# A change to a kernel

A Trainium2 kernel in raw Bass. Each change is traced through the code before it is run; then its result is given, and at the end why.

## The kernel

This version passes the check below. Parts that the changes do not touch are left out, as marked.

~~~python
from contextlib import ExitStack
import concourse.bass as bass
from concourse import mybir
ALU = mybir.AluOpType
ACT = mybir.ActivationFunctionType
F32 = mybir.dt.float32
F32R = mybir.dt.float32r
BF16 = mybir.dt.bfloat16
I32 = mybir.dt.int32
U32 = mybir.dt.uint32
AX_X = mybir.AxisListType.X
def gated_block(nc, x, ctx_in, group_prob, mask, g_xattn, g_ffn, wq, bq, wk, bk, wv, bv, wo, bo,
                ln_gamma, ln_beta, router_w, gate_up_w, down_w, sh_gate_up_w, sh_down_w, out):
    P = 128
    B, S, D = x.shape
    S2 = ctx_in.shape[1]
    KP = S2 + S2 % 2
    H, DH = 16, D // 16
    G = 4
    HG = H // G
    TPB = S // P
    NT = B * TPB
    TOK = B * S
    E, F = down_w.shape[0], down_w.shape[1]
    FS = sh_down_w.shape[0]
    FC = F // P
    TOPK = 2
    PAIRS = TOPK * NT
    SLOT_TILES = TOK * TOPK // P + E - 1
    JC = SLOT_TILES + SLOT_TILES % 2
    EPS = 1e-5
    SP = 3 * P // G
    QU = 2 * P
    QSCALE = float(DH) ** -0.5
    assert D == P and FS == P and H == G * HG and HG * KP <= 512
# ... lines 36 to 39 left out
    normed_dram = nc.dram_tensor("normed_rows", (TOK, D), F32, kind="Internal").ap()
    chosen_dram = nc.dram_tensor("chosen_rows", (TOPK * TOK + SLOT_TILES * P, D), F32, kind="Internal").ap()
    with ExitStack() as ctx:
        def sb(name, shape, dt=F32):
            return ctx.enter_context(nc.sbuf_tensor(name, shape, dt))
        attention = ExitStack()
        def at(name, shape, dt=F32):
            return attention.enter_context(nc.sbuf_tensor(name, shape, dt))
        def sem(name):
            return ctx.enter_context(nc.semaphore(name))
        quad = ctx.enter_context(nc.psum_tensor("banks0to3", [P, 4, 512], F32))
        bank = [quad[:, i, :] for i in range(4)] + \
            [ctx.enter_context(nc.psum_tensor(f"bank{i}", [P, 512], F32))[:] for i in range(4, 8)]
# ... lines 53 to 56 left out
        router_sb = sb("router_sb", [P, E])
# ... lines 58 to 64 left out
        ones = sb("ones", [P, P], BF16)
        upto = sb("upto", [P, E, E])
        iota_i = sb("iota_i", [P, P], I32)
        iota_f = sb("iota_f", [P, P])
        row_i = sb("row_i", [P, PAIRS], I32)
        row_f = sb("row_f", [P, PAIRS])
        dump_i = sb("dump_i", [P, JC], I32)
        dump_f = sb("dump_f", [P, JC])
        neghalf = sb("neghalf", [P, NT])
        z_sb = sb("z_sb", [P, NT, D])
        zT = sb("zT", [P, TOK])
        tanh_g = sb("tanh_g", [P, 2])
        xb = sb("xb", [P, NT, D])
        x1 = sb("x1", [P, NT, D])
# ... lines 79 to 117 left out
        stats2 = sb("stats2", [P, NT, 6])
        meanvar2 = sb("meanvar2", [P, NT, 2])
        veps2 = sb("veps2", [P, NT])
        rstd2 = sb("rstd2", [P, NT])
        veps3 = sb("veps3", [P, NT])
        rstd3 = sb("rstd3", [P, NT])
        rr = sb("rr", [P, NT])
        z2 = z_sb
        x2T = zT
# ... lines 127 to 131 left out
        member = sb("member", [P, NT, E], BF16)
        gap = sb("gap", [P, NT])
        egap = sb("egap", [P, NT])
        egap1 = sb("egap1", [P, NT])
        wgt = sb("wgt", [P, TOPK, NT])
        wgt_g = sb("wgt_g", [P, TOPK, NT])
# ... lines 138 to 147 left out
        slot_i = sb("slot_i", [P, PAIRS], I32)
        sj_i = sb("sj_i", [P, PAIRS], I32)
        sr_i = sb("sr_i", [P, PAIRS], I32)
        sj_f = sb("sj_f", [P, PAIRS])
        sr_f = sb("sr_f", [P, PAIRS])
        hot_rt = sb("hot_r", [P, PAIRS, P], F32R)
        hot_r = hot_rt[:]
        hot_j = sb("hot_j", [P, PAIRS, JC])
        w_hi = sb("w_hi", [P, PAIRS], F32R)
        vals = sb("vals", [P, PAIRS, 4])
        hot_v = sb("hot_v", [P, PAIRS, 4, JC], F32R)
        row_l = sb("row_l", [P, JC])
        row_li = sb("row_li", [P, JC], I32)
        used = sb("used", [P, JC])
        gidx = sb("gidx", [P, JC], I32)
        sidx = sb("sidx", [P, JC], I32)
        wslot = sb("wslot", [P, JC])
# ... lines 165 to 170 left out
        sh_hT = sb("sh_hT", [P, TOK])
        base = sb("base", [P, NT, D])
# ... lines 173 to 195 left out
        def _(sp):
# ... lines 197 to 219 left out
            sp.dma_start(shgu_sb[:], sh_gate_up_w).then_inc(s["sh_in"], 16)
            sp.dma_start(shdown_sb[:], sh_down_w).then_inc(s["sh_in"], 16)
            for e in range(E):
                sp.dma_start(gu_sb[:, e * 2 * F:(e + 1) * 2 * F], gate_up_w[e]).then_inc(s["w_in"], 16)
                sp.dma_start(down_sb[:, e * FC * D:(e + 1) * FC * D].rearrange("p (c d) -> p c d", c=FC),
                             down_w[e].rearrange("(c p) d -> p c d", p=P)).then_inc(s["w_in"], 16)
            sp.wait_ge(s["z2_s"], NT)
            sp.dma_start(normed_dram.rearrange("(t p) d -> p t d", p=P), z2[:]).then_inc(s["z2_out"], 16)
            sp.wait_ge(s["scat_s"], 16 * SLOT_TILES)
            sp.dma_start(chosen[:], chosen_dram[0:TOPK * TOK, :].rearrange("(k t p) d -> p k t d", k=TOPK, p=P))\
                .then_inc(s["chosen_s"], 16)
            sp.wait_ge(s["result_s"], 1)
            sp.dma_start(out_tiles, result[:]).then_inc(s["out_s"], 16)
            sp.wait_ge(s["out_s"], 16)
        @block.gpsimd
        def _(pool):
# ... lines 236 to 242 left out
            for b in range(B):
                half = slice(b * TPB, (b + 1) * TPB)
                pool.wait_ge(s["veps_s"], b + 1)
                pool.tensor_tensor(rstd[:, half], veps[:, half], neghalf[:, half], ALU.pow).then_inc(s["rstd_s"], 1)
            pool.wait_ge(s["ident_s"], 1)
            pool.tensor_copy(ident_r[:], ident[:]).then_inc(s["identr_s"], 1)
            pool.memset(k_stack[:, :, :, :, S2:KP].bitcast(F32), 0.0).then_inc(s["kz_s"], 1)
            pool.memset(v_pad[:], 0.0).then_inc(s["vz_s"], 1)
            pool.iota(row_i[:], [[TOK, TOPK], [P, NT]], base=0, channel_multiplier=1).then_inc(s["iota_s"], 1)
            pool.iota(dump_i[:], [[P, JC]], base=TOPK * TOK, channel_multiplier=1).then_inc(s["iota_s"], 1)
            pool.memset(ones[:], 1.0).then_inc(s["const"], 1)
            pool.memset(earlier[:], 1.0).then_inc(s["const"], 1)
            pool.memset(upto[:], 1.0).then_inc(s["const"], 1)
# ... lines 256 to 276 left out
            for t in range(NT):
# ... lines 278 to 283 left out
                if t == 1:
                    pool.wait_ge(s["bog_s"], 1)
                    pool.wait_ge(s["x_in0"], 16)
                    pool.wait_ge(s["x_in1"], 16)
                    pool.tensor_tensor(xb[:], x_sb[:], bo_g[:].rearrange("p (a d) -> p a d", a=1).to_broadcast([P, NT, D]),
                                       ALU.add).then_inc(s["xb_s"], 1)
            pool.wait_ge(s["ve2_s"], 1)
            pool.tensor_tensor(rstd2[:], veps2[:], neghalf[:], ALU.pow).then_inc(s["rs2_s"], 1)
            pool.wait_ge(s["ve3_s"], 1)
            pool.tensor_tensor(rstd3[:], veps3[:], neghalf[:], ALU.pow).then_inc(s["rs3_s"], 1)
            pool.wait_ge(s["z2_out"], 16)
            pool.wait_ge(s["list_s"], 3)
            def gather(j):
                if j >= 2:
                    pool.wait_ge(s["xgT_ps"], j - 1)
                pool.indirect_dma_start(xg[:, j % 2, :], None, normed_dram,
                                        bass.IndirectOffsetOnAxis(ap=gidx[:, j:j + 1], axis=0))\
                    .then_inc(s[f"xg_s{j % 2}"], 16)
            def scatter(j):
                pool.wait_ge(s["yy_s"], j + 1)
                pool.indirect_dma_start(chosen_dram, bass.IndirectOffsetOnAxis(ap=sidx[:, j:j + 1], axis=0),
                                        y_all[:, j, :], None).then_inc(s["scat_s"], 16)
            for j in range(SLOT_TILES):
                gather(j)
# ... lines 308 to 315 left out
            def evac(dst, src):
                return act.activation(dst, src, ACT.Copy)
            def thrice(dst, src):
                return act.activation(dst[:], src[:].rearrange("p (g a r) -> p g a r", g=G, a=1)
                                      .to_broadcast([P, G, 3, P // G]), ACT.Copy)
# ... lines 321 to 336 left out
            def q_round(n):
                for g in range(G):
                    act.wait_ge(s["q_ps"], n * G + g + 1)
                    act.activation(q_stack[:, g, n * QU:(n + 1) * QU], bank[4 + g][0:SP, 0:QU],
                                   ACT.Identity, bias=bq_sb[:, g:g + 1]).then_inc(s["qhi_s"], 1)
# ... lines 342 to 345 left out
            def exp_tile(t):
                u = t % 2
                act.wait_ge(s["shift_s"], t + 1)
                if t >= 2:
                    act.wait_ge(s["prob_s"], t - 1)
                    act.wait_ge(s["sum_s"], t - 1)
                act.activation(expd[:, u], shifted[:, u], ACT.Exp).then_inc(s["exp_s"], 1)
# ... lines 353 to 384 left out
            def silu_tile(j, u):
                act.wait_ge(s["clip_s"], j + 1)
                act.activation(silu[:, u], gate[:, u], ACT.Silu).then_inc(s["silu_s"], 1)
            def hidT_tile(j, u):
                act.wait_ge(s["hT_ps"], j + 1)
                evac(hidT[:, u], bank[6]).then_inc(s["hT_s"], 1)
            def y_tile(j, u):
                act.wait_ge(s["yy_ps"], j + 1)
                act.activation(y_all[:, bass.ds(j, 1), :].rearrange("p a d -> p (a d)"), bank[7][:, 0:D],
                               ACT.Copy, scale=wslot[:, bass.ds(j, 1)]).then_inc(s["yy_s"], 1)
# ... lines 395 to 411 left out
        def _(pe):
# ... lines 413 to 417 left out
            def rows_transposed(b):
                pe.wait_ge(s["z_s"], TPB * (b + 1))
                for t in range(TPB):
                    m = pe.transpose(bank[b][:, t * P:(t + 1) * P], z_sb[:, b * TPB + t, :], ident[:])
                m.then_inc(s["zT_ps"], 1)
# ... lines 423 to 445 left out
            def values():
                pe.wait_ge(s["v_in"], 32)
                pe.wait_ge(s["qlo_s"], G + 1)
                pe.wait_ge(s["qhi_s"], G + 1)
                for b in range(B):
                    m = pe.matmul(bank[4][0:S2, b * D:(b + 1) * D], ctxT[:, b, :], wv_sb[:], start=True, stop=True)
                m.then_inc(s["v_ps"], 1)
# ... lines 453 to 477 left out
            def attend(t):
                b, u = t // TPB, t % 2
                pe.wait_ge(s["prob_s"], t + 1)
                if t == 0:
                    pe.wait_ge(s["v_s"], B * HG)
                    pe.wait_ge(s["qlo_s"], TOK // QU * G)
                    pe.wait_ge(s["qhi_s"], TOK // QU * G)
                def turn(i):
                    k = HG * t + i
                    if k >= 2:
                        pe.wait_ge(s["pt_sb"], k - 1)
                    for g in range(G):
                        m = pe.transpose(bank[4 + i % 2][0:S2, g * P:(g + 1) * P], prob[:, u, G * g + i, :], ident[:])
                    m.then_inc(s["pt_ps"], 1)
                def weigh(i):
                    pe.wait_ge(s["pt_sb"], HG * t + i + 1)
                    if i == 0 and t >= 2:
                        pe.wait_ge(s["x1_s"], t - 1)
                    for g in range(G):
                        m = pe.matmul(bank[6 + u][32 * g:32 * g + 32, 0:P],
                                      v_pad[:, b, g, i].rearrange("p a d -> p (a d)"), probT[0:S2, u, i, g, :],
                                      start=(i == 0), stop=(i == HG - 1))
                    return m
                turn(0)
                turn(1)
                for i in range(HG):
                    m = weigh(i)
                    if i + 2 < HG:
                        turn(i + 2)
                    elif i + 2 == HG and t + 3 < NT:
                        scores(t + 3)
                m.then_inc(s["o_ps"], 1)
                pe.wait_ge(s["rwide_s"], t + 1)
                pe.transpose(bank[6 + u][:, P:2 * P], rsum_wide[:, u].rearrange("p h d -> p (h d)"), ident[:])\
                    .then_inc(s["r_ps"], 1)
            def project(t):
                pe.wait_ge(s["att_s"], t + 1)
                if t == 0:
                    pe.wait_ge(s["small_in"], 32)
                pe.matmul(bank[6 + t % 2][:, 2 * P:2 * P + D], attT[:, t % 2], wo_sb[:], start=True, stop=True).then_inc(s["y_ps"], 1)
# ... lines 518 to 524 left out
                    attend(t - 2)
                if t >= 3:
                    project(t - 3)
            for b in range(B):
                pe.wait_ge(s["z2_s"], TPB * (b + 1))
                for t in range(TPB):
                    m = pe.transpose(bank[b][:, t * P:(t + 1) * P], z2[:, b * TPB + t, :], ident[:])
                m.then_inc(s["x2_ps"], 1)
            for t in range(NT):
                if t % TPB == 0:
                    pe.wait_ge(s["x2_s"], t // TPB + 1)
                m = pe.matmul(bank[2][:, t * E:(t + 1) * E], x2T[:, t * P:(t + 1) * P], router_sb[:],
                              start=True, stop=True)
            m.then_inc(s["log_ps"], 1)
            pe.wait_ge(s["sh_in"], 32)
            pe.wait_ge(s["x2_s"], B)
            for b in range(B):
                pe.matmul(bank[b], shgu_sb[:, 0:FS], x2T[:, b * S:(b + 1) * S], start=True, stop=True)
                pe.matmul(bank[4 + b], shgu_sb[:, FS:2 * FS], x2T[:, b * S:(b + 1) * S], start=True, stop=True)\
                    .then_inc(s["shg_ps"], 1)
            pe.wait_ge(s["member_s"], 1)
            rank = bank[3][:, 0:NT * E]
            for t in range(NT - 1):
                n = NT - 1 - t
                pe.matmul(bank[3][:, (t + 1) * E:NT * E], ones[:], member[:, t:t + 1, :].to_broadcast([P, n, E]),
                          start=(t == 0), stop=False, skip_group_check=True)
            m = pe.matmul(rank, earlier[:], member[:].rearrange("p t e -> p (t e)"), start=False, stop=True,
                          skip_group_check=True)
            m.then_inc(s["rank_ps"], 1)
            for t in range(NT):
                m = pe.matmul(bank[6][:, 0:E], ones[:], member[:, t, :], start=(t == 0), stop=(t == NT - 1))
            m.then_inc(s["cnt_ps"], 1)
            pe.wait_ge(s["hotr_s"], 1)
            pe.wait_ge(s["vals_s"], 1)
            for n in range(PAIRS):
                m = pe.matmul(bank[7][:, 0:4 * JC], hot_r[:, n, :], hot_v[:, n].rearrange("p v j -> p (v j)"),
                              start=(n == 0), stop=(n == PAIRS - 1))
            m.then_inc(s["list_ps"], 1)
            for b in range(B):
                pe.wait_ge(s["shh_s"], b + 1)
                for t in range(TPB):
                    m = pe.matmul(bank[b][:, t * D:(t + 1) * D], sh_hT[:, (b * TPB + t) * P:(b * TPB + t + 1) * P],
                                  shdown_sb[:], start=True, stop=True)
                m.then_inc(s["shd_ps"], 1)
            def rows_tile(j, u, nth):
                pe.wait_ge(s[f"xg_s{u}"], nth * 16)
                if not isinstance(j, int) or j > 0:
                    pe.wait_ge(s["xgT_s"], j)
                pe.transpose(bank[0][:, 0:P], xg[:, u], ident[:]).then_inc(s["xgT_ps"], 1)
            def gate_up_tile(j, u):
                e = pe.value_load(exp_i[0:1, bass.ds(j, 1)], min_val=0, max_val=E - 1)
                pe.wait_ge(s["xgT_s"], j + 1)
                if not isinstance(j, int) or j > 1:
                    pe.wait_ge(s["hid_s"], j - 1)
                pe.matmul(bank[2 + u], xgT[:, u], gu_sb[:, bass.ds(e * (2 * F), F)], start=True, stop=True)\
                    .then_inc(s["gu_ps"], 1)
                pe.matmul(bank[4 + u], xgT[:, u], gu_sb[:, bass.ds(e * (2 * F) + F, F)], start=True, stop=True)\
                    .then_inc(s["gu_ps"], 1)
            def hidden_tile(j, u):
                pe.wait_ge(s["hid_s"], j + 1)
                if not isinstance(j, int) or j > 0:
                    pe.wait_ge(s["hT_s"], j)
                for c in range(FC):
                    m = pe.transpose(bank[6][:, c * P:(c + 1) * P], hid[:, u, c * P:(c + 1) * P], ident[:])
                m.then_inc(s["hT_ps"], 1)
            def down_tile(j, u):
                e = pe.value_load(exp_i[0:1, bass.ds(j, 1)], min_val=0, max_val=E - 1)
                pe.wait_ge(s["hT_s"], j + 1)
                if not isinstance(j, int) or j > 0:
                    pe.wait_ge(s["yy_s"], j)
                for c in range(FC):
                    m = pe.matmul(bank[7][:, 0:D], hidT[:, u, c * P:(c + 1) * P],
                                  down_sb[:, bass.ds(e * (FC * D) + c * D, D)], start=(c == 0), stop=(c == FC - 1))
                m.then_inc(s["yy_ps"], 1)
            pe.wait_ge(s["w_in"], 16 * 2 * E)
            pe.wait_ge(s["expert_s"], 1)
            pe.wait_ge(s["base_s"], NT)
            pe.wait_ge(s["list_s"], 3)
            rows_tile(0, 0, 1)
            rows_tile(1, 1, 1)
            gate_up_tile(0, 0)
            rows_tile(2, 0, 2)
            gate_up_tile(1, 1)
            hidden_tile(0, 0)
            rows_tile(3, 1, 2)
            gate_up_tile(2, 0)
            hidden_tile(1, 1)
            down_tile(0, 0)
            with pe.Fori(0, (SLOT_TILES - 5) // 2) as i:
                for v in range(2):
                    rows_tile(i * 2 + (4 + v), v % 2, i + 3)
# ... lines 616 to 627 left out
        def _(dve):
            steps = [0]
            def step(ins):
                steps[0] += 1
                ins.then_inc(s["dstep"], 1)
                dve.wait_ge(s["dstep"], steps[0])
            def layer_stats(b):
                dve.wait_ge(s[f"x_in{b}"], 16)
                tiles = range(b * TPB, (b + 1) * TPB)
                for t in tiles:
                    dve.bn_stats(stats[:, t, :], x_sb[:, t, :]).then_inc(s["stats_s"], 1)
                for t in tiles:
                    dve.wait_ge(s["stats_s"], t + 1)
                    dve.bn_aggr(meanvar[:, t, :], stats[:, t, :]).then_inc(s["mv_s"], 1)
                dve.wait_ge(s["mv_s"], TPB * (b + 1))
                half = slice(b * TPB, (b + 1) * TPB)
                dve.tensor_scalar(veps[:, half], meanvar[:, half, 1], EPS, None, ALU.add).then_inc(s["veps_s"], 1)
            def normalised(b):
                dve.wait_ge(s["rstd_s"], b + 1)
                for t in range(b * TPB, (b + 1) * TPB):
                    dve.tensor_scalar(z_sb[:, t, :], x_sb[:, t, :], meanvar[:, t, 0:1], rstd[:, t:t + 1],
                                      ALU.subtract, ALU.mult).then_inc(s["z_s"], 1)
# ... lines 650 to 678 left out
            def q_low(n):
                mid = slice(P // G, 2 * P // G)
                for g in range(G):
                    dve.wait_ge(s["qhi_s"], n * G + g + 1)
                    q_mid = q_stack[mid, g, n * QU:(n + 1) * QU]
                    dve.scalar_tensor_tensor(out=q_mid, in0=bank[4 + g][mid, 0:QU],
                                             scalar=bq_sb[mid, g:g + 1], in1=q_mid.bitcast(F32), op0=ALU.add,
                                             op1=ALU.subtract).then_inc(s["qlo_s"], 1)
            def values_padded():
                dve.wait_ge(s["v_ps"], 1)
                dve.wait_ge(s["v_in"], 32)
                dve.wait_ge(s["vz_s"], 1)
                for b in range(B):
                    for i in range(HG):
                        dve.tensor_tensor(
                            v_pad[:, b, :, i, i, :],
                            bank[4][0:S2, b * D:(b + 1) * D].rearrange("p (g i d) -> p g i d", g=G, i=HG)[:, :, i, :],
                            bv_sb[:].rearrange("p (g i d) -> p g i d", g=G, i=HG)[:, :, i, :], ALU.add)\
                            .then_inc(s["v_s"], 1)
            q_low(0)
            def soft_sum(t):
                u = t % 2
                dve.wait_ge(s["exp_s"], t + 1)
                dve.tensor_reduce(sums[:, u, :], expd[:, u], AX_X, ALU.add).then_inc(s["sum_s"], 1)
                dve.wait_ge(s["sum_s"], t + 1)
                dve.reciprocal(rsum[:, u, :], sums[:, u, :]).then_inc(s["rsum_s"], 1)
                dve.wait_ge(s["rsum_s"], t + 1)
                if t >= 2:
                    dve.wait_ge(s["r_ps"], t - 1)
                dve.tensor_copy(rsum_wide[:, u], rsum[:, u, :].rearrange("p (h a) -> p h a", a=1)
                                .to_broadcast([P, H, DH])).then_inc(s["rwide_s"], 1)
            def normalise(t):
                u = t % 2
                dve.wait_ge(s["r_sb"], t + 1)
                if t >= 2:
                    dve.wait_ge(s["y_ps"], t - 1)
                dve.tensor_tensor(attT[:, u], bank[6 + u][:, 0:P], rsumT[:, u], ALU.mult).then_inc(s["att_s"], 1)
            def residual(t):
                dve.wait_ge(s["y_ps"], t + 1)
                if t == 0:
                    dve.wait_ge(s["xb_s"], 1)
                dve.scalar_tensor_tensor(out=x1[:, t, :], in0=bank[6 + t % 2][:, 2 * P:2 * P + D], scalar=tanh_g[:, 0:1], in1=xb[:, t, :],
                                         op0=ALU.mult, op1=ALU.add).then_inc(s["x1_s"], 1)
            def stats_2(t):
                dve.wait_ge(s["x1_s"], t + 1)
                dve.bn_stats(stats2[:, t, :], x1[:, t, :]).then_inc(s["st2_s"], 1)
            score_view = quad[:, :, 0:HG * KP].rearrange("p g (i k) -> p g i k", i=HG)[:, :, :, 0:S2]
            def by_group(ap):
                return ap.rearrange("p (g i) k -> p g i k", g=G)
            for t in range(NT + 4):
                u = t % 2
                if t < NT:
                    if t == 2:
# ... lines 732 to 754 left out
                    normalise(t - 3)
                if 1 <= t < NT + 1:
                    soft_sum(t - 1)
            stats_2(NT - 1)
            for t in range(NT):
                dve.wait_ge(s["st2_s"], t + 1)
                dve.bn_aggr(meanvar2[:, t, :], stats2[:, t, :]).then_inc(s["mv2_s"], 1)
            dve.wait_ge(s["mv2_s"], NT)
            dve.tensor_scalar(veps2[:], meanvar2[:, :, 1], EPS, None, ALU.add).then_inc(s["ve2_s"], 1)
            dve.wait_ge(s["rs2_s"], 1)
            step(dve.tensor_tensor(rr[:], rstd2[:], rstd2[:], ALU.mult))
            step(dve.tensor_tensor(rr[:], rr[:], meanvar2[:, :, 1], ALU.mult))
            dve.tensor_scalar(veps3[:], rr[:], EPS, None, ALU.add).then_inc(s["ve3_s"], 1)
            dve.wait_ge(s["ve3_s"], 1)
            dve.wait_ge(s["rs3_s"], 1)
            step(dve.tensor_tensor(rr[:], rstd2[:], rstd3[:], ALU.mult))
            for t in range(NT):
                dve.tensor_scalar(z2[:, t, :], x1[:, t, :], meanvar2[:, t, 0:1], rr[:, t:t + 1],
                                  ALU.subtract, ALU.mult).then_inc(s["z2_s"], 1)
            dve.wait_ge(s["iota_s"], 4)
            dve.tensor_copy(iota_f[:], iota_i[:])
            dve.tensor_copy(row_f[:], row_i[:])
            step(dve.tensor_copy(dump_f[:], dump_i[:]))
            dve.wait_ge(s["log_ps"], 1)
            step(dve.tensor_copy(logit[:], bank[2][:, 0:NT * E].rearrange("p (t e) -> p t e", t=NT)))
            for t in range(NT):
                m = dve.max(best[:, t, :], logit[:, t, :])
# ... lines 782 to 791 left out
                                      ALU.is_equal)
            step(m)
            dve.tensor_tensor(member[:], onehot[:, 0], onehot[:, 1], ALU.add).then_inc(s["member_s"], 1)
            for b in range(B):
                dve.wait_ge(s["shg_ps"], b + 1)
                dve.tensor_scalar(sh_gate[:, b * S:(b + 1) * S], bank[b], -10.0, 10.0, ALU.max, ALU.min)\
                    .then_inc(s["shc_s"], 1)
            dve.wait_ge(s["egap_s"], 1)
            step(dve.tensor_scalar(egap1[:], egap[:], 1.0, None, ALU.add))
            step(dve.reciprocal(wgt[:, 0, :], egap1[:]))
            step(dve.tensor_tensor(wgt[:, 1, :], wgt[:, 0, :], egap[:], ALU.mult))
            step(dve.tensor_scalar(wgt_g[:], wgt[:], tanh_g[:, 1:2], None, ALU.mult))
            step(dve.tensor_copy(w_hi[:], wgt_g[:].rearrange("p k t -> p (k t)")))
            dve.wait_ge(s["cnt_ps"], 1)
            step(dve.tensor_scalar(cnt_i[:], bank[6][:, 0:E], float(P - 1), None, ALU.add))
            step(dve.tensor_scalar(tiles_i[:], cnt_i[:], 7, None, ALU.logical_shift_right))
            step(dve.tensor_copy(tiles_f[:], tiles_i[:]))
            dve.wait_ge(s["const"], 7)
            step(dve.tensor_tensor(tiles_sq[:], upto[:], tiles_f[:].rearrange("p (a e) -> p a e", a=1)
                                   .to_broadcast([P, E, E]), ALU.mult))
            step(dve.tensor_reduce(tiles_incl[:], tiles_sq[:], AX_X, ALU.add))
            step(dve.tensor_tensor(tiles_excl[:], tiles_incl[:], tiles_f[:], ALU.subtract))
            step(dve.tensor_scalar(start[:], tiles_excl[:], float(P), None, ALU.mult))
            dve.wait_ge(s["rank_ps"], 1)
            step(dve.tensor_tensor(slot_te[:], bank[3][:, 0:NT * E].rearrange("p (t e) -> p t e", t=NT),
                                   start[:].rearrange("p (a e) -> p a e", a=1).to_broadcast([P, NT, E]), ALU.add))
            for k in range(TOPK):
# ... lines 819 to 821 left out
            step(dve.tensor_copy(slot_i[:], slot_f[:]))
            dve.tensor_scalar(sj_i[:], slot_i[:], 7, None, ALU.logical_shift_right)
            step(dve.tensor_scalar(sr_i[:], slot_i[:], P - 1, None, ALU.bitwise_and))
            dve.tensor_copy(sj_f[:], sj_i[:])
            step(dve.tensor_copy(sr_f[:], sr_i[:]))
            dve.tensor_copy(vals[:, :, 0], row_f[:])
            dve.memset(vals[:, :, 1], 1.0)
            dve.tensor_copy(vals[:, :, 2], w_hi[:].bitcast(F32))
            dve.tensor_tensor(vals[:, :, 3], wgt_g[:].rearrange("p k t -> p (k t)"), w_hi[:].bitcast(F32), ALU.subtract)
            dve.tensor_tensor(hot_r, iota_f[:].rearrange("p (a r) -> p a r", a=1).to_broadcast([P, PAIRS, P]),
                              sr_f[:].rearrange("p (n a) -> p n a", a=1).to_broadcast([P, PAIRS, P]), ALU.is_equal)\
                .then_inc(s["hotr_s"], 1)
            step(dve.tensor_tensor(hot_j[:], iota_f[:, 0:JC].rearrange("p (a j) -> p a j", a=1).to_broadcast([P, PAIRS, JC]),
                                   sj_f[:].rearrange("p (n a) -> p n a", a=1).to_broadcast([P, PAIRS, JC]), ALU.is_equal))
            dve.tensor_tensor(hot_v[:], hot_j[:].rearrange("p n (a j) -> p n a j", a=1).to_broadcast([P, PAIRS, 4, JC]),
                              vals[:].rearrange("p n (v a) -> p n v a", a=1).to_broadcast([P, PAIRS, 4, JC]), ALU.mult)\
                .then_inc(s["vals_s"], 1)
            step(dve.tensor_tensor(past[:], tiles_incl[:].rearrange("p (a e) -> p a e", a=1).to_broadcast([P, JC, E]),
                                   iota_f[:, 0:JC].rearrange("p (j a) -> p j a", a=1).to_broadcast([P, JC, E]),
                                   ALU.is_le))
            step(dve.tensor_reduce(exp_f[:], past[:], AX_X, ALU.add))
            step(dve.tensor_scalar(exp_c[:], exp_f[:], float(E - 1), None, ALU.min))
            dve.tensor_copy(exp_i[:], exp_c[:]).then_inc(s["expert_s"], 1)
            dve.wait_ge(s["list_ps"], 1)
            step(dve.tensor_copy(row_l[:], bank[7][:, 0:JC]))
            dve.tensor_tensor(used[:], bank[7][:, JC:2 * JC], dump_f[:], ALU.mult)
            step(dve.tensor_copy(row_li[:], row_l[:]))
            dve.tensor_scalar(gidx[:], row_li[:], TOK - 1, None, ALU.bitwise_and).then_inc(s["list_s"], 1)
            step(dve.tensor_tensor(used[:], dump_f[:], used[:], ALU.subtract))
            dve.tensor_tensor(sidx[:], row_l[:], used[:], ALU.add).then_inc(s["list_s"], 1)
            step(dve.tensor_copy(wslot[:], bank[7][:, 2 * JC:3 * JC]))
            dve.tensor_tensor(wslot[:], bank[7][:, 3 * JC:4 * JC], wslot[:], ALU.add).then_inc(s["list_s"], 1)
            for b in range(B):
                c = slice(b * S, (b + 1) * S)
                dve.wait_ge(s["shsilu_s"], b + 1)
                dve.tensor_tensor(sh_hT[:, c], bank[4 + b], sh_silu[:, c], ALU.mult).then_inc(s["shh_s"], 1)
            for t in range(NT):
                b = t // TPB
                dve.wait_ge(s["shd_ps"], b + 1)
                dve.scalar_tensor_tensor(out=base[:, t, :], in0=bank[b][:, (t % TPB) * D:(t % TPB + 1) * D],
                                         scalar=tanh_g[:, 1:2], in1=x1[:, t, :], op0=ALU.mult, op1=ALU.add)\
                    .then_inc(s["base_s"], 1)
            def rows_copy(j, u):
                dve.wait_ge(s["xgT_ps"], j + 1)
                if not isinstance(j, int) or j > 1:
                    dve.wait_ge(s["gu_ps"], (j - 1) * 2)
                dve.tensor_scalar(xgT[:, u], bank[0][:, 0:P], col_sb[:, 0:1], col_sb[:, 1:2], ALU.mult, ALU.add)\
                    .then_inc(s["xgT_s"], 1)
            def clip_tile(j, u):
                dve.wait_ge(s["gu_ps"], j * 2 + 1)
                if not isinstance(j, int) or j > 1:
                    dve.wait_ge(s["silu_s"], j - 1)
                dve.tensor_scalar(gate[:, u], bank[2 + u], -10.0, 10.0, ALU.max, ALU.min).then_inc(s["clip_s"], 1)
            def hid_tile(j, u):
                dve.wait_ge(s["silu_s"], j + 1)
                dve.wait_ge(s["gu_ps"], j * 2 + 2)
                if not isinstance(j, int) or j > 1:
                    dve.wait_ge(s["hT_ps"], j - 1)
                dve.tensor_tensor(hid[:, u], bank[4 + u], silu[:, u], ALU.mult).then_inc(s["hid_s"], 1)
# ... lines 881 to 899 left out
_INS = ['x', 'ctx_1024', 'fside_BxSxS2_0', 'mask_BxSxS2_ik1', 'g_xattn', 'g_ffn', 'L0_xattn_wq_k', 'L0_xattn_wq_b',
# ... lines 901 to 903 left out
def kernel(**inputs):
# ... lines 905 to 910 left out
    for name in _INS:
        a = _np.ascontiguousarray(inputs[name])
        arrays[f"in_{name}_dram"] = a
        args.append(nc.dram_tensor(f"in_{name}_dram", a.shape, _mybir.dt.from_np(a.dtype), kind="ExternalInput").ap())
    shape = inputs["x"].shape
    args.append(nc.dram_tensor("out_0_dram", shape, _mybir.dt.float32, kind="ExternalOutput").ap())
# ... lines 917 to 920 left out
~~~

## The check

Each version is built for the chip and then run in the instruction-level simulator with its race detector on. The run must end, and the outputs must be finite and agree with the reference within bounds. A version can fail by a data race, a semaphore race, a deadlock, NaN or inf, wrong values, a read of memory that it has not written, or a refusal by the build. The simulator fills memory that was never written with NaN and refuses most reads of bytes that still belong to an earlier tile.

## Change 1, to the kernel above

~~~diff
--- before.py
+++ after.py
@@ -29,6 +29,7 @@
     SLOT_TILES = TOK * TOPK // P + E - 1
     JC = SLOT_TILES + SLOT_TILES % 2
     EPS = 1e-5
+    NV = 5
     SP = 3 * P // G
     QU = 2 * P
     QSCALE = float(DH) ** -0.5
@@ -66,8 +67,9 @@
         upto = sb("upto", [P, E, E])
         iota_i = sb("iota_i", [P, P], I32)
         iota_f = sb("iota_f", [P, P])
-        row_i = sb("row_i", [P, PAIRS], I32)
-        row_f = sb("row_f", [P, PAIRS])
+        iota_b = sb("iota_b", [P, P], BF16)
+        part_col = sb("part_col", [P, PAIRS], I32)
+        tile_row = sb("tile_row", [P, PAIRS], I32)
         dump_i = sb("dump_i", [P, JC], I32)
         dump_f = sb("dump_f", [P, JC])
         neghalf = sb("neghalf", [P, NT])
@@ -118,9 +120,6 @@
         stats2 = sb("stats2", [P, NT, 6])
         meanvar2 = sb("meanvar2", [P, NT, 2])
         veps2 = sb("veps2", [P, NT])
-        rstd2 = sb("rstd2", [P, NT])
-        veps3 = sb("veps3", [P, NT])
-        rstd3 = sb("rstd3", [P, NT])
         rr = sb("rr", [P, NT])
         z2 = z_sb
         x2T = zT
@@ -148,17 +147,16 @@
         slot_i = sb("slot_i", [P, PAIRS], I32)
         sj_i = sb("sj_i", [P, PAIRS], I32)
         sr_i = sb("sr_i", [P, PAIRS], I32)
-        sj_f = sb("sj_f", [P, PAIRS])
-        sr_f = sb("sr_f", [P, PAIRS])
-        hot_rt = sb("hot_r", [P, PAIRS, P], F32R)
-        hot_r = hot_rt[:]
-        hot_j = sb("hot_j", [P, PAIRS, JC])
-        w_hi = sb("w_hi", [P, PAIRS], F32R)
-        vals = sb("vals", [P, PAIRS, 4])
-        hot_v = sb("hot_v", [P, PAIRS, 4, JC], F32R)
-        row_l = sb("row_l", [P, JC])
+        sj_b = sb("sj_b", [P, PAIRS], BF16)
+        sr_b = sb("sr_b", [P, PAIRS], BF16)
+        hot_r = sb("hot_r", [P, PAIRS, P], BF16)
+        hot_j = sb("hot_j", [P, PAIRS, JC], BF16)
+        w_rest = sb("w_rest", [P, 2, PAIRS])
+        vals = sb("vals", [P, PAIRS, NV], BF16)
+        hot_v = sb("hot_v", [P, PAIRS, NV, JC], BF16)
+        lists = sb("lists", [P, NV, JC])
         row_li = sb("row_li", [P, JC], I32)
-        used = sb("used", [P, JC])
+        unused = sb("unused", [P, JC])
         gidx = sb("gidx", [P, JC], I32)
         sidx = sb("sidx", [P, JC], I32)
         wslot = sb("wslot", [P, JC])
@@ -223,8 +221,10 @@
                 sp.dma_start(gu_sb[:, e * 2 * F:(e + 1) * 2 * F], gate_up_w[e]).then_inc(s["w_in"], 16)
                 sp.dma_start(down_sb[:, e * FC * D:(e + 1) * FC * D].rearrange("p (c d) -> p c d", c=FC),
                              down_w[e].rearrange("(c p) d -> p c d", p=P)).then_inc(s["w_in"], 16)
-            sp.wait_ge(s["z2_s"], NT)
-            sp.dma_start(normed_dram.rearrange("(t p) d -> p t d", p=P), z2[:]).then_inc(s["z2_out"], 16)
+            for b in range(B):
+                half = slice(b * TPB, (b + 1) * TPB)
+                sp.wait_ge(s["z2_s"], TPB * (b + 1))
+                sp.dma_start(normed_dram.rearrange("(t p) d -> p t d", p=P)[:, half], z2[:, half]).then_inc(s["z2_out"], 16)
             sp.wait_ge(s["scat_s"], 16 * SLOT_TILES)
             sp.dma_start(chosen[:], chosen_dram[0:TOPK * TOK, :].rearrange("(k t p) d -> p k t d", k=TOPK, p=P))\
                 .then_inc(s["chosen_s"], 16)
@@ -248,8 +248,9 @@
             pool.tensor_copy(ident_r[:], ident[:]).then_inc(s["identr_s"], 1)
             pool.memset(k_stack[:, :, :, :, S2:KP].bitcast(F32), 0.0).then_inc(s["kz_s"], 1)
             pool.memset(v_pad[:], 0.0).then_inc(s["vz_s"], 1)
-            pool.iota(row_i[:], [[TOK, TOPK], [P, NT]], base=0, channel_multiplier=1).then_inc(s["iota_s"], 1)
-            pool.iota(dump_i[:], [[P, JC]], base=TOPK * TOK, channel_multiplier=1).then_inc(s["iota_s"], 1)
+            pool.iota(part_col[:], [[0, PAIRS]], base=0, channel_multiplier=1).then_inc(s["iota_s"], 1)
+            pool.iota(tile_row[:], [[TOK, TOPK], [P, NT]], base=TOPK * TOK, channel_multiplier=0).then_inc(s["iota_s"], 1)
+            pool.iota(dump_i[:], [[P, JC]], base=2 * TOPK * TOK, channel_multiplier=1).then_inc(s["iota_s"], 1)
             pool.memset(ones[:], 1.0).then_inc(s["const"], 1)
             pool.memset(earlier[:], 1.0).then_inc(s["const"], 1)
             pool.memset(upto[:], 1.0).then_inc(s["const"], 1)
@@ -287,12 +288,12 @@
                     pool.wait_ge(s["x_in1"], 16)
                     pool.tensor_tensor(xb[:], x_sb[:], bo_g[:].rearrange("p (a d) -> p a d", a=1).to_broadcast([P, NT, D]),
                                        ALU.add).then_inc(s["xb_s"], 1)
-            pool.wait_ge(s["ve2_s"], 1)
-            pool.tensor_tensor(rstd2[:], veps2[:], neghalf[:], ALU.pow).then_inc(s["rs2_s"], 1)
-            pool.wait_ge(s["ve3_s"], 1)
-            pool.tensor_tensor(rstd3[:], veps3[:], neghalf[:], ALU.pow).then_inc(s["rs3_s"], 1)
-            pool.wait_ge(s["z2_out"], 16)
-            pool.wait_ge(s["list_s"], 3)
+            for b in range(B):
+                half = slice(b * TPB, (b + 1) * TPB)
+                pool.wait_ge(s["ve2_s"], b + 1)
+                pool.tensor_tensor(rr[:, half], veps2[:, half], neghalf[:, half], ALU.pow).then_inc(s["rr_s"], 1)
+            pool.wait_ge(s["z2_out"], 16 * B)
+            pool.wait_ge(s["list_s"], 1)
             def gather(j):
                 if j >= 2:
                     pool.wait_ge(s["xgT_ps"], j - 1)
@@ -301,6 +302,8 @@
                     .then_inc(s[f"xg_s{j % 2}"], 16)
             def scatter(j):
                 pool.wait_ge(s["yy_s"], j + 1)
+                if j == 0:
+                    pool.wait_ge(s["list_s"], 2)
                 pool.indirect_dma_start(chosen_dram, bass.IndirectOffsetOnAxis(ap=sidx[:, j:j + 1], axis=0),
                                         y_all[:, j, :], None).then_inc(s["scat_s"], 16)
             for j in range(SLOT_TILES):
@@ -525,24 +528,29 @@
                     attend(t - 2)
                 if t >= 3:
                     project(t - 3)
-            for b in range(B):
+            def logits(b):
                 pe.wait_ge(s["z2_s"], TPB * (b + 1))
                 for t in range(TPB):
                     m = pe.transpose(bank[b][:, t * P:(t + 1) * P], z2[:, b * TPB + t, :], ident[:])
                 m.then_inc(s["x2_ps"], 1)
-            for t in range(NT):
-                if t % TPB == 0:
-                    pe.wait_ge(s["x2_s"], t // TPB + 1)
-                m = pe.matmul(bank[2][:, t * E:(t + 1) * E], x2T[:, t * P:(t + 1) * P], router_sb[:],
-                              start=True, stop=True)
-            m.then_inc(s["log_ps"], 1)
-            pe.wait_ge(s["sh_in"], 32)
-            pe.wait_ge(s["x2_s"], B)
-            for b in range(B):
+                pe.wait_ge(s["x2_s"], b + 1)
+                for t in range(b * TPB, (b + 1) * TPB):
+                    m = pe.matmul(bank[2][:, t * E:(t + 1) * E], x2T[:, t * P:(t + 1) * P], router_sb[:],
+                                  start=True, stop=True)
+                m.then_inc(s["log_ps"], 1)
+            def shared_up(b):
+                if b == 0:
+                    pe.wait_ge(s["sh_in"], 32)
                 pe.matmul(bank[b], shgu_sb[:, 0:FS], x2T[:, b * S:(b + 1) * S], start=True, stop=True)
                 pe.matmul(bank[4 + b], shgu_sb[:, FS:2 * FS], x2T[:, b * S:(b + 1) * S], start=True, stop=True)\
                     .then_inc(s["shg_ps"], 1)
+            logits(0)
+            shared_up(0)
+            logits(1)
             pe.wait_ge(s["member_s"], 1)
+            for t in range(NT):
+                m = pe.matmul(bank[6][:, 0:E], ones[:], member[:, t, :], start=(t == 0), stop=(t == NT - 1))
+            m.then_inc(s["cnt_ps"], 1)
             rank = bank[3][:, 0:NT * E]
             for t in range(NT - 1):
                 n = NT - 1 - t
@@ -551,19 +559,18 @@
             m = pe.matmul(rank, earlier[:], member[:].rearrange("p t e -> p (t e)"), start=False, stop=True,
                           skip_group_check=True)
             m.then_inc(s["rank_ps"], 1)
-            for t in range(NT):
-                m = pe.matmul(bank[6][:, 0:E], ones[:], member[:, t, :], start=(t == 0), stop=(t == NT - 1))
-            m.then_inc(s["cnt_ps"], 1)
-            pe.wait_ge(s["hotr_s"], 1)
+            shared_up(1)
             pe.wait_ge(s["vals_s"], 1)
             for n in range(PAIRS):
-                m = pe.matmul(bank[7][:, 0:4 * JC], hot_r[:, n, :], hot_v[:, n].rearrange("p v j -> p (v j)"),
+                m = pe.matmul(bank[7][:, 0:NV * JC], hot_r[:, n, :], hot_v[:, n].rearrange("p v j -> p (v j)"),
                               start=(n == 0), stop=(n == PAIRS - 1))
             m.then_inc(s["list_ps"], 1)
             for b in range(B):
                 pe.wait_ge(s["shh_s"], b + 1)
+                if b == 0:
+                    pe.wait_ge(s["shc_s"], B)
                 for t in range(TPB):
-                    m = pe.matmul(bank[b][:, t * D:(t + 1) * D], sh_hT[:, (b * TPB + t) * P:(b * TPB + t + 1) * P],
+                    m = pe.matmul(bank[(1, 6)[b]][:, t * D:(t + 1) * D], sh_hT[:, (b * TPB + t) * P:(b * TPB + t + 1) * P],
                                   shdown_sb[:], start=True, stop=True)
                 m.then_inc(s["shd_ps"], 1)
             def rows_tile(j, u, nth):
@@ -598,17 +605,17 @@
                 m.then_inc(s["yy_ps"], 1)
             pe.wait_ge(s["w_in"], 16 * 2 * E)
             pe.wait_ge(s["expert_s"], 1)
-            pe.wait_ge(s["base_s"], NT)
-            pe.wait_ge(s["list_s"], 3)
             rows_tile(0, 0, 1)
             rows_tile(1, 1, 1)
             gate_up_tile(0, 0)
             rows_tile(2, 0, 2)
             gate_up_tile(1, 1)
+            pe.wait_ge(s["base_s"], NT)
             hidden_tile(0, 0)
             rows_tile(3, 1, 2)
             gate_up_tile(2, 0)
             hidden_tile(1, 1)
+            pe.wait_ge(s["list_s"], 1)
             down_tile(0, 0)
             with pe.Fori(0, (SLOT_TILES - 5) // 2) as i:
                 for v in range(2):
@@ -725,6 +732,19 @@
             score_view = quad[:, :, 0:HG * KP].rearrange("p g (i k) -> p g i k", i=HG)[:, :, :, 0:S2]
             def by_group(ap):
                 return ap.rearrange("p (g i) k -> p g i k", g=G)
+            def variance_2(b):
+                half = slice(b * TPB, (b + 1) * TPB)
+                for t in range(b * TPB, (b + 1) * TPB):
+                    dve.wait_ge(s["st2_s"], t + 1)
+                    dve.bn_aggr(meanvar2[:, t, :], stats2[:, t, :]).then_inc(s["mv2_s"], 1)
+                dve.wait_ge(s["mv2_s"], TPB * (b + 1))
+                dve.tensor_scalar(veps2[:, half], meanvar2[:, half, 1], 1.0 + EPS, EPS * EPS, ALU.mult, ALU.add)\
+                    .then_inc(s["ve2_s"], 1)
+            def normalised_2(b):
+                dve.wait_ge(s["rr_s"], b + 1)
+                for t in range(b * TPB, (b + 1) * TPB):
+                    dve.tensor_scalar(z2[:, t, :], x1[:, t, :], meanvar2[:, t, 0:1], rr[:, t:t + 1],
+                                      ALU.subtract, ALU.mult).then_inc(s["z2_s"], 1)
             for t in range(NT + 4):
                 u = t % 2
                 if t < NT:
@@ -755,27 +775,21 @@
                     normalise(t - 3)
                 if 1 <= t < NT + 1:
                     soft_sum(t - 1)
+                if t == NT:
+                    dve.wait_ge(s["iota_s"], 5)
+                    dve.tensor_copy(iota_f[:], iota_i[:])
+                    dve.tensor_copy(iota_b[:], iota_i[:])
+                    dve.tensor_copy(vals[:, :, 0], part_col[:])
+                    dve.tensor_copy(vals[:, :, 1], tile_row[:])
+                    step(dve.tensor_copy(dump_f[:], dump_i[:]))
+                if t == NT + 1:
+                    variance_2(0)
+                if t == NT + 2:
+                    normalised_2(0)
             stats_2(NT - 1)
-            for t in range(NT):
-                dve.wait_ge(s["st2_s"], t + 1)
-                dve.bn_aggr(meanvar2[:, t, :], stats2[:, t, :]).then_inc(s["mv2_s"], 1)
-            dve.wait_ge(s["mv2_s"], NT)
-            dve.tensor_scalar(veps2[:], meanvar2[:, :, 1], EPS, None, ALU.add).then_inc(s["ve2_s"], 1)
-            dve.wait_ge(s["rs2_s"], 1)
-            step(dve.tensor_tensor(rr[:], rstd2[:], rstd2[:], ALU.mult))
-            step(dve.tensor_tensor(rr[:], rr[:], meanvar2[:, :, 1], ALU.mult))
-            dve.tensor_scalar(veps3[:], rr[:], EPS, None, ALU.add).then_inc(s["ve3_s"], 1)
-            dve.wait_ge(s["ve3_s"], 1)
-            dve.wait_ge(s["rs3_s"], 1)
-            step(dve.tensor_tensor(rr[:], rstd2[:], rstd3[:], ALU.mult))
-            for t in range(NT):
-                dve.tensor_scalar(z2[:, t, :], x1[:, t, :], meanvar2[:, t, 0:1], rr[:, t:t + 1],
-                                  ALU.subtract, ALU.mult).then_inc(s["z2_s"], 1)
-            dve.wait_ge(s["iota_s"], 4)
-            dve.tensor_copy(iota_f[:], iota_i[:])
-            dve.tensor_copy(row_f[:], row_i[:])
-            step(dve.tensor_copy(dump_f[:], dump_i[:]))
-            dve.wait_ge(s["log_ps"], 1)
+            variance_2(1)
+            normalised_2(1)
+            dve.wait_ge(s["log_ps"], B)
             step(dve.tensor_copy(logit[:], bank[2][:, 0:NT * E].rearrange("p (t e) -> p t e", t=NT)))
             for t in range(NT):
                 m = dve.max(best[:, t, :], logit[:, t, :])
@@ -792,26 +806,31 @@
                                       ALU.is_equal)
             step(m)
             dve.tensor_tensor(member[:], onehot[:, 0], onehot[:, 1], ALU.add).then_inc(s["member_s"], 1)
-            for b in range(B):
+            def shared_clip(b):
                 dve.wait_ge(s["shg_ps"], b + 1)
                 dve.tensor_scalar(sh_gate[:, b * S:(b + 1) * S], bank[b], -10.0, 10.0, ALU.max, ALU.min)\
                     .then_inc(s["shc_s"], 1)
+            weights = wgt_g[:].rearrange("p k t -> p (k t)")
             dve.wait_ge(s["egap_s"], 1)
             step(dve.tensor_scalar(egap1[:], egap[:], 1.0, None, ALU.add))
-            step(dve.reciprocal(wgt[:, 0, :], egap1[:]))
-            step(dve.tensor_tensor(wgt[:, 1, :], wgt[:, 0, :], egap[:], ALU.mult))
-            step(dve.tensor_scalar(wgt_g[:], wgt[:], tanh_g[:, 1:2], None, ALU.mult))
-            step(dve.tensor_copy(w_hi[:], wgt_g[:].rearrange("p k t -> p (k t)")))
+            dve.reciprocal(wgt[:, 0, :], egap1[:])
             dve.wait_ge(s["cnt_ps"], 1)
             step(dve.tensor_scalar(cnt_i[:], bank[6][:, 0:E], float(P - 1), None, ALU.add))
+            dve.tensor_tensor(wgt[:, 1, :], wgt[:, 0, :], egap[:], ALU.mult)
             step(dve.tensor_scalar(tiles_i[:], cnt_i[:], 7, None, ALU.logical_shift_right))
+            dve.tensor_scalar(wgt_g[:], wgt[:], tanh_g[:, 1:2], None, ALU.mult)
             step(dve.tensor_copy(tiles_f[:], tiles_i[:]))
             dve.wait_ge(s["const"], 7)
+            dve.tensor_copy(vals[:, :, 2], weights)
             step(dve.tensor_tensor(tiles_sq[:], upto[:], tiles_f[:].rearrange("p (a e) -> p a e", a=1)
                                    .to_broadcast([P, E, E]), ALU.mult))
+            dve.tensor_tensor(w_rest[:, 0, :], weights, vals[:, :, 2], ALU.subtract)
             step(dve.tensor_reduce(tiles_incl[:], tiles_sq[:], AX_X, ALU.add))
+            dve.tensor_copy(vals[:, :, 3], w_rest[:, 0, :])
             step(dve.tensor_tensor(tiles_excl[:], tiles_incl[:], tiles_f[:], ALU.subtract))
+            dve.tensor_tensor(w_rest[:, 1, :], w_rest[:, 0, :], vals[:, :, 3], ALU.subtract)
             step(dve.tensor_scalar(start[:], tiles_excl[:], float(P), None, ALU.mult))
+            dve.tensor_copy(vals[:, :, 4], w_rest[:, 1, :])
             dve.wait_ge(s["rank_ps"], 1)
             step(dve.tensor_tensor(slot_te[:], bank[3][:, 0:NT * E].rearrange("p (t e) -> p t e", t=NT),
                                    start[:].rearrange("p (a e) -> p a e", a=1).to_broadcast([P, NT, E]), ALU.add))
@@ -822,35 +841,33 @@
             step(dve.tensor_copy(slot_i[:], slot_f[:]))
             dve.tensor_scalar(sj_i[:], slot_i[:], 7, None, ALU.logical_shift_right)
             step(dve.tensor_scalar(sr_i[:], slot_i[:], P - 1, None, ALU.bitwise_and))
-            dve.tensor_copy(sj_f[:], sj_i[:])
-            step(dve.tensor_copy(sr_f[:], sr_i[:]))
-            dve.tensor_copy(vals[:, :, 0], row_f[:])
-            dve.memset(vals[:, :, 1], 1.0)
-            dve.tensor_copy(vals[:, :, 2], w_hi[:].bitcast(F32))
-            dve.tensor_tensor(vals[:, :, 3], wgt_g[:].rearrange("p k t -> p (k t)"), w_hi[:].bitcast(F32), ALU.subtract)
-            dve.tensor_tensor(hot_r, iota_f[:].rearrange("p (a r) -> p a r", a=1).to_broadcast([P, PAIRS, P]),
-                              sr_f[:].rearrange("p (n a) -> p n a", a=1).to_broadcast([P, PAIRS, P]), ALU.is_equal)\
-                .then_inc(s["hotr_s"], 1)
-            step(dve.tensor_tensor(hot_j[:], iota_f[:, 0:JC].rearrange("p (a j) -> p a j", a=1).to_broadcast([P, PAIRS, JC]),
-                                   sj_f[:].rearrange("p (n a) -> p n a", a=1).to_broadcast([P, PAIRS, JC]), ALU.is_equal))
-            dve.tensor_tensor(hot_v[:], hot_j[:].rearrange("p n (a j) -> p n a j", a=1).to_broadcast([P, PAIRS, 4, JC]),
-                              vals[:].rearrange("p n (v a) -> p n v a", a=1).to_broadcast([P, PAIRS, 4, JC]), ALU.mult)\
+            dve.tensor_copy(sj_b[:], sj_i[:])
+            step(dve.tensor_copy(sr_b[:], sr_i[:]))
+            dve.tensor_tensor(hot_j[:], iota_b[:, 0:JC].rearrange("p (a j) -> p a j", a=1).to_broadcast([P, PAIRS, JC]),
+                              sj_b[:].rearrange("p (n a) -> p n a", a=1).to_broadcast([P, PAIRS, JC]), ALU.is_equal)
+            step(dve.tensor_tensor(hot_r[:], iota_b[:].rearrange("p (a r) -> p a r", a=1).to_broadcast([P, PAIRS, P]),
+                                   sr_b[:].rearrange("p (n a) -> p n a", a=1).to_broadcast([P, PAIRS, P]), ALU.is_equal))
+            dve.tensor_tensor(hot_v[:], hot_j[:].rearrange("p n (a j) -> p n a j", a=1).to_broadcast([P, PAIRS, NV, JC]),
+                              vals[:].rearrange("p n (v a) -> p n v a", a=1).to_broadcast([P, PAIRS, NV, JC]), ALU.mult)\
                 .then_inc(s["vals_s"], 1)
+            shared_clip(0)
+            shared_clip(1)
+            dve.wait_ge(s["list_ps"], 1)
+            step(dve.tensor_copy(lists[:], bank[7][:, 0:NV * JC].rearrange("p (v j) -> p v j", v=NV)))
+            step(dve.tensor_tensor(row_li[:], lists[:, 0, :], lists[:, 1, :], ALU.add))
+            dve.tensor_scalar(gidx[:], row_li[:], TOK - 1, None, ALU.bitwise_and).then_inc(s["list_s"], 1)
+            step(dve.scalar_tensor_tensor(out=unused[:], in0=lists[:, 1, :], scalar=0.0, in1=dump_f[:],
+                                          op0=ALU.is_equal, op1=ALU.mult))
+            dve.scalar_tensor_tensor(out=sidx[:], in0=row_li[:], scalar=-float(TOPK * TOK), in1=unused[:],
+                                     op0=ALU.add, op1=ALU.add).then_inc(s["list_s"], 1)
+            step(dve.tensor_tensor(wslot[:], lists[:, 2, :], lists[:, 3, :], ALU.add))
+            dve.tensor_tensor(wslot[:], wslot[:], lists[:, 4, :], ALU.add).then_inc(s["list_s"], 1)
             step(dve.tensor_tensor(past[:], tiles_incl[:].rearrange("p (a e) -> p a e", a=1).to_broadcast([P, JC, E]),
                                    iota_f[:, 0:JC].rearrange("p (j a) -> p j a", a=1).to_broadcast([P, JC, E]),
                                    ALU.is_le))
             step(dve.tensor_reduce(exp_f[:], past[:], AX_X, ALU.add))
             step(dve.tensor_scalar(exp_c[:], exp_f[:], float(E - 1), None, ALU.min))
             dve.tensor_copy(exp_i[:], exp_c[:]).then_inc(s["expert_s"], 1)
-            dve.wait_ge(s["list_ps"], 1)
-            step(dve.tensor_copy(row_l[:], bank[7][:, 0:JC]))
-            dve.tensor_tensor(used[:], bank[7][:, JC:2 * JC], dump_f[:], ALU.mult)
-            step(dve.tensor_copy(row_li[:], row_l[:]))
-            dve.tensor_scalar(gidx[:], row_li[:], TOK - 1, None, ALU.bitwise_and).then_inc(s["list_s"], 1)
-            step(dve.tensor_tensor(used[:], dump_f[:], used[:], ALU.subtract))
-            dve.tensor_tensor(sidx[:], row_l[:], used[:], ALU.add).then_inc(s["list_s"], 1)
-            step(dve.tensor_copy(wslot[:], bank[7][:, 2 * JC:3 * JC]))
-            dve.tensor_tensor(wslot[:], bank[7][:, 3 * JC:4 * JC], wslot[:], ALU.add).then_inc(s["list_s"], 1)
             for b in range(B):
                 c = slice(b * S, (b + 1) * S)
                 dve.wait_ge(s["shsilu_s"], b + 1)
@@ -858,7 +875,7 @@
             for t in range(NT):
                 b = t // TPB
                 dve.wait_ge(s["shd_ps"], b + 1)
-                dve.scalar_tensor_tensor(out=base[:, t, :], in0=bank[b][:, (t % TPB) * D:(t % TPB + 1) * D],
+                dve.scalar_tensor_tensor(out=base[:, t, :], in0=bank[(1, 6)[b]][:, (t % TPB) * D:(t % TPB + 1) * D],
                                          scalar=tanh_g[:, 1:2], in1=x1[:, t, :], op0=ALU.mult, op1=ALU.add)\
                     .then_inc(s["base_s"], 1)
             def rows_copy(j, u):
~~~

### Trace

**Step 1, the diff in order.**
- `NV = 5`; `row_i`/`row_f` give way to `iota_b`, `part_col`, `tile_row`.
- `rstd2`, `veps3`, `rstd3` removed.
- Routing operands become bf16: `sj_b`, `sr_b`, `hot_r`, `hot_j`, `vals`, `hot_v`. New: `w_rest`, `lists`, `unused`.
- SP stores `z2` in two halves on `z2_out`.
- Pool: three iotas instead of two; `rr` by one pow per half (`ve2_s`, `rr_s`); gather waits `list_s` 1, scatter 0 waits 2.
- PE: `logits(b)`, `shared_up(b)`; counts (bank 6) before ranks (bank 3); list product in bank 7 is NV*JC wide; shared down goes to banks 1 and 6; `base_s` and `list_s` waits move later.
- DVE: `variance_2`, `normalised_2` and early copies enter the loop; weight splitting is interleaved; shared clips move after `vals_s`; new list arithmetic; base reads banks 1 and 6.

**Step 2, sizes.** `matmul(bank[b], ..., x2T[:, b*S:(b+1)*S])` fills a 512-column bank, so S=512, TPB=4. The two-way bank indexing and `logits(1)` give B=2, NT=8, TOK=1024, PAIRS=16. With E=8 as an example, SLOT_TILES=23, JC=24, NV*JC=120, which fits 512 fp32 columns. E is not printed.

**Step 3, is the single pow the same statistic?** The old product was rsqrt(v+e) times rsqrt(v/(v+e)+e). The argument product is v+e(v+e) = v(1+e)+e². The new line uses `1.0 + EPS, EPS * EPS, ALU.mult, ALU.add`. Equal.

**Step 4, are bf16 row numbers exact?** `part_col` is 0..127. `tile_row` is 2048 + 1024k + 128t, at most 3968 = 31*128, so eight significant bits suffice. The sum is formed in fp32 from PSUM. `& 1023` leaves 128t+p. For a filled slot, `sidx` is row minus 2048, giving 0..2047. For an empty slot both lists are 0, so `unused` = 4096+128j+p and `sidx` = 2048+128j+p, inside the dump area for j up to 22. A filled slot has `lists[:,1]` at least 2048, so `is_equal` to 0 is false. Weights use three bf16 parts, enough for fp32 precision here.

**Step 5, same-engine reads on DVE.** The Trainium skill's vector page warns that DRAIN does not make a same-engine read-after-write safe. Chain: `reciprocal(wgt[:,0])`, step(`cnt_i`), `wgt[:,1]`, step(`tiles_i`), `wgt_g`, step(`tiles_f`), `vals 2`, step(`tiles_sq`), `w_rest 0`, step(`tiles_incl`), `vals 3`, step(`tiles_excl`), `w_rest 1`, step(`start`), `vals 4`, step(`slot_te`). Each link has a waited, later DVE instruction between, and the vector queue is strict FIFO. `hot_j` is covered by step(`hot_r`), which also orders `hot_r` for PE's `vals_s` wait. `sj_b` is covered by step(`sr_b`). `lists`, `row_li`, `unused` and the first `wslot` are each stepped.

**Step 6, does `variance_2(0)` run too early?** Loop t=9 needs `st2_s` 4. The loop ends at t=11 and `stats_2(NT-1)` follows it, consistent with one tile per trip, tile 4 by t=9. The exact calls are left out. `normalised_2(0)` at t=10 waits `rr_s` 1. Pool reaches that pow after its NT loop; no printed line there needs z2. PE needs z2 only after the last `project`. No cycle appears.

**Step 7, z2 overwrites `z_sb`.** Its first readers are PE's `rows_transposed`. DVE has by then waited on `y_ps`, incremented later on PE, whose matmuls complete in program order. Both SP stores read halves after `z2_s` 4 and 8. Gather requires `z2_out` 32, the full count of both, so partial increments cannot satisfy it.

**Step 8, PSUM.**
- Bank 0: `logits(0)` waits `x2_s` 1 before `shared_up(0)` overwrites it. `rows_tile(0)` reuses it after `expert_s`, later than both clips on DVE.
- Bank 1: `shared_up(1)` follows `x2_s` 2; shared down 0 waits `shc_s` B=2, so the clip has read it.
- Bank 2: DVE reads logits at `log_ps` 2, after both halves.
- Bank 3: `slot_te` is read before `vals_s`; gate tile 1 comes later.
- Banks 4 and 5: after attention, then read by the `sh_hT` product. Gate tile 0 waits `xgT_s` 1, issued after all base work.
- Bank 6: counts are read before shared down 1; `base_s` 8 now precedes `hidden_tile(0)`.
- Bank 7: `lists` is copied in one step before `list_s` 1, which `down_tile(0)` awaits.

**Step 9, does ACT read `wslot` too soon now that PE waits only `list_s` 1?** `down_tile(0)` follows `base_s` 8, and DVE issues the last `wslot` add before base. FIFO completion covers it. Scatter 0 waits `list_s` 2, when `sidx` is written; gather needs only `gidx`, at 1. `exp_i` is closed by `expert_s`.

**Step 10, semaphores.** `iota_s` rises from 4 to 5 with one more iota. `rr_s` is new; how `s` is filled is left out. Removed `hotr_s`, `ve3_s`, `rs2_s`, `rs3_s` have no printed waiter remaining.

**Step 11, clips moved behind `egap_s`.** DVE now waits `egap_s` before incrementing `shc_s`. A hang would require ACT to queue the shared Silu before the egap work. That ACT order is left out; egap depends only on routing values available before the clips, so nothing printed forces the cycle.

**Step 12, early writes to `vals`.** At t=8 `dve.tensor_copy(vals[:, :, 0], part_col[:])` runs while attention is live. `vals` is allocated after the `at` tensors, and where `attention` is closed is left out. If it closes before `vals`, these bytes could belong to an attention buffer still in use. `iota_b` and `dump_f` come earlier than that block. Printed lines neither show nor exclude the overlap.

**Step 13, legality.** Pool touches SBUF only. Each VectorE instruction has at most one PSUM input. The bf16 matmul operands are both bf16 with fp32 output. Mixed int32/fp32 inputs are converted on load, and the integers stay below 2^24.

**Step 14, weighing.** No printed fault survives. The riskiest new access is the early `vals` write, open on its placement; next is the egap and clip order. The riskiest visible reuse, bank 6, is closed by `pe.wait_ge(s["base_s"], NT)`. The forecast is a pass, discounted for the unseen allocation and ACT order.

Verdict before the run: it passes the check (chance of passing: 62 in 100).

### Result

The version passed the check.

## Why change 1 passed

A near version deadlocked:

~~~text
DeadlockException: Deadlock detected!
simulate(): machine quiescent with 17 timeline(s) still parked — deadlock:
  core 0 I-1216: parked on SemWait { wait: SyncWait { sync_type: semaphore, id: 152, ant_name: Some("hotr_s"), wait_mode: sem_ge_imm, wait_value: Some(1), wait_reg: None }, receive_overhead_ns: 12 }
  core 0 I-174: parked on SemWait { wait: SyncWait { sync_type: semaphore, id: 189, ant_name: Some("list_s"), wait_mode: sem_ge_imm, wait_value: Some(1), wait_reg: None }, receive_overhead_ns: 8 }
[cut]
~~~

From that version to this one:

~~~diff
--- before.py
+++ after.py
@@ -561,5 +561,4 @@
             m.then_inc(s["rank_ps"], 1)
             shared_up(1)
-            pe.wait_ge(s["hotr_s"], 1)
             pe.wait_ge(s["vals_s"], 1)
             for n in range(PAIRS):
~~~

The easiest place to break was the handoff to the list matmuls. The change drops `.then_inc(s["hotr_s"], 1)` from the write of `hot_r` and puts that write in `step(...)`. DVE then waits `dstep` before issuing `hot_v`, whose completion increments `vals_s`. PE's `pe.wait_ge(s["vals_s"], 1)` therefore covers both operands of `matmul(bank[7]..., hot_r..., hot_v...)`. `hot_j` comes before the stepped `hot_r` in a strict FIFO queue, so it is covered too.

The near version differs only by `pe.wait_ge(s["hotr_s"], 1)` left on PE. No printed line of the changed kernel increments `hotr_s`, and the message shows I-1216 parked on `hotr_s` at 1. PE then never reaches `m.then_inc(s["list_ps"], 1)`. DVE likely stops at `dve.wait_ge(s["list_ps"], 1)`, so `gidx` is never made. I-174, parked on `list_s` at 1, is likely Pool's wait before the gathers. The output cut hides the other timelines. The rule comes from the code and the message: a wait whose increment was removed can never be met. The kernel before the change held the same wait, but its `hot_r` write carried the increment.

The trace in hindsight. Step 5 decided it: `hot_r` and `hot_j` are ordered before `vals_s`. Step 10 closed the other half, since `hotr_s` has no printed waiter left. The near run bears out Step 10; the pass is consistent with Step 5.

Step 11 rested on the left-out ACT order and Step 12 on the left-out closing of `attention`. The pass settles both for the simulator: no hang came from waiting `egap_s` before the clips, and no fault from the early `vals` writes was reported. Step 6 leaned on unprinted `stats_2` calls, and the run ended. Step 2's E=8 was an example only. Chip behaviour was not run.

To carry over. When a change merges two producer signals into one, check that every wait on the dropped semaphore goes with its increment, and that the remaining signal is ordered after the write that lost its own.
